# A change to a kernel

A Trainium2 kernel in Tile. Each change is traced through the code before it is run; then its result is given, and at the end why.

## The inputs

From the reference program:

~~~python
kernel_name = 'mk_seq_postln_d1_jaxref_r4_c9e7ab'
_drawn_inputs = setup_inputs
def setup_inputs(seed: int=0):
    np.random.seed(seed)
    _w = jnp.asarray
    def _L0_attn_setup():
        import jax, jax.numpy as jnp
        import numpy as np
        B, T, D_MODEL, D_STATE = (8, 512, 256, 64)
        key = jax.random.key(seed)
        ks = jax.random.split(key, 11)
        def lecun(k, shape):
            fan_in = shape[0]
            return jax.random.normal(k, shape, jnp.float32) / jnp.sqrt(jnp.float32(fan_in))
        return {'x': jax.random.normal(ks[0], (B, T, D_MODEL), jnp.float32), 'W_in': lecun(ks[1], (D_MODEL, D_STATE)), 'b_in': jnp.zeros((D_STATE,), jnp.float32), 'W_gate': lecun(ks[2], (D_MODEL, D_MODEL)), 'b_gate': jnp.zeros((D_MODEL,), jnp.float32), 'A': lecun(ks[3], (D_STATE, D_STATE)), 'Bm': lecun(ks[4], (D_STATE, D_STATE)), 'C': lecun(ks[5], (D_MODEL, D_STATE)), 'D': lecun(ks[6], (D_MODEL, D_STATE)), 'W_out': lecun(ks[7], (D_MODEL, D_MODEL)), 'b_out': jnp.zeros((D_MODEL,), jnp.float32)}
    _L0_attn_in = _L0_attn_setup()
    def _L0_ffn_setup():
        import jax, jax.numpy as jnp
        import numpy as np
        def _binarize(w):
            alpha = jax.lax.stop_gradient(jnp.mean(jnp.abs(w), axis=1, keepdims=True))
            bw = alpha * jnp.sign(w)
            return w + jax.lax.stop_gradient(bw - w)
        key = jax.random.key(seed)
        k1, k2, k3, k4, k5 = jax.random.split(key, 5)
        D, H = (256, 1024)
        x = jax.random.normal(k1, (64, 196, D), dtype=jnp.float32)
        w1 = jax.random.normal(k2, (H, D), dtype=jnp.float32) * 0.02
        b1 = jax.random.normal(k3, (H,), dtype=jnp.float32) * 0.02
        w2 = jax.random.normal(k4, (D, H), dtype=jnp.float32) * 0.02
        b2 = jax.random.normal(k5, (D,), dtype=jnp.float32) * 0.02
        return {'x': x, 'w1': w1, 'b1': b1, 'w2': w2, 'b2': b2}
    _L0_ffn_in = _L0_ffn_setup()
    _d = {'L0_attn_x': _L0_attn_in['x'], 'L0_attn_W_in': _L0_attn_in['W_in'], 'L0_attn_b_in': _L0_attn_in['b_in'], 'L0_attn_W_gate': _L0_attn_in['W_gate'], 'L0_attn_b_gate': _L0_attn_in['b_gate'], 'L0_attn_A': _L0_attn_in['A'], 'L0_attn_Bm': _L0_attn_in['Bm'], 'L0_attn_C': _L0_attn_in['C'], 'L0_attn_D': _L0_attn_in['D'], 'L0_attn_W_out': _L0_attn_in['W_out'], 'L0_attn_b_out': _L0_attn_in['b_out'], 'L0_ffn_w1': _L0_ffn_in['w1'], 'L0_ffn_b1': _L0_ffn_in['b1'], 'L0_ffn_w2': _L0_ffn_in['w2'], 'L0_ffn_b2': _L0_ffn_in['b2']}
    _x0 = _d['L0_attn_x']
    _d['L0_attn_x'] = jax.random.normal(jax.random.fold_in(jax.random.key(seed), 1), (2, 4096, 256), dtype=_x0.dtype)
    del _x0
    return _d
def setup_inputs(seed=0):
    import zlib
    import numpy as np
    out = dict(_drawn_inputs(seed))
    spreads = {'L0_attn_b_in': (0.0, 0.52), 'L0_attn_b_gate': (0.0, 0.727), 'L0_attn_b_out': (0.0, 0.1)}
    factors = {'L0_ffn_b1': 8.0, 'L0_ffn_b2': 2.923}
    for name, (base, spread) in spreads.items():
        noise = np.random.default_rng([zlib.crc32(name.encode()), seed]).standard_normal(out[name].shape)
        drawn = base * np.exp(spread * noise) if base else spread * noise
        out[name] = jnp.asarray(drawn.astype(out[name].dtype))
    for name, factor in factors.items():
        out[name] = (out[name] * factor).astype(out[name].dtype)
    return out
~~~

## The kernel

This version passes the check below.

~~~python
from contextlib import ExitStack
import concourse.bass as bass
import concourse.tile as tile
from concourse import mybir
from concourse._compat import with_exitstack
from concourse.masks import make_identity
FP = mybir.dt.float32
FR = mybir.dt.float32r
I32 = mybir.dt.int32
AF = mybir.ActivationFunctionType
ALU = mybir.AluOpType
AX = mybir.AxisListType
PSUM = bass.MemoryType.PSUM
P = 128
B, T, DM, S, H = 2, 4096, 256, 64, 1024
KD = DM // P
KH = H // P
SEG = 64
L = T // SEG
WARM = 48
N = 512
HN = N // 2
SPC = N // SEG
NC = L // SPC
TB = N // P
EPS = 1e-5
TOL = 2.0**-20
TGB = 9
XTB = 8
OB = 1
ROWS = (slice(0, S), slice(S, P))
@with_exitstack
def gated_recurrence_then_binary_ffn(
    ctx: ExitStack,
    tc: tile.TileContext,
    x: bass.AP,
    xT: bass.AP,
    W_in: bass.AP,
    b_in: bass.AP,
    W_gate: bass.AP,
    b_gate: bass.AP,
    AB: bass.AP,
    CD: bass.AP,
    W_out: bass.AP,
    b_out: bass.AP,
    w1: bass.AP,
    w1T: bass.AP,
    b1: bass.AP,
    w2T: bass.AP,
    b2: bass.AP,
    out: bass.AP,
):
    nc = tc.nc
    cp = ctx.enter_context(tc.tile_pool(name="const", bufs=1))
    xp = ctx.enter_context(tc.tile_pool(name="xin", bufs=2))
    wk = ctx.enter_context(tc.tile_pool(name="work", bufs=2))
    sm = ctx.enter_context(tc.tile_pool(name="small", bufs=4))
    p_s = ctx.enter_context(tc.tile_pool(name="p_s", bufs=1, space=PSUM))
    p_m = ctx.enter_context(tc.tile_pool(name="p_m", bufs=1, space=PSUM))
    p_1 = ctx.enter_context(tc.tile_pool(name="p_1", bufs=3, space=PSUM))
    p_2 = ctx.enter_context(tc.tile_pool(name="p_2", bufs=1, space=PSUM))
    st = [cp.tile([P, L + 1, SEG], FP, name=f"st{b}") for b in range(B)]
    h_of = [st[b][ROWS[b]] for b in range(B)]
    u_of = [st[b][ROWS[1 - b]] for b in range(B)]
    w_in = cp.tile([P, KD, S], FP, name="w_in")
    ab = cp.tile([P, B, S], FP, name="ab")
    cd = cp.tile([P, B, DM], FP, name="cd")
    w_gate = cp.tile([P, KD, DM], FP, name="w_gate")
    w_out = cp.tile([P, KD, DM], FP, name="w_out")
    sg1 = cp.tile([P, KD, H], FR, name="sg1")
    sg2 = cp.tile([P, KH, DM], FR, name="sg2")
    bin_c = cp.tile([P, 1], FP, name="bin_c")
    bg_c = cp.tile([P, KD], FP, name="bg_c")
    b1_c = cp.tile([P, KH], FP, name="b1_c")
    al1 = cp.tile([P, KH], FP, name="al1")
    al2 = wk.tile([P, 2, DM], FP, tag="y", name="al2", bufs=1)
    bo_r = cp.tile([P, DM], FP, name="bo_r")
    b2_r = cp.tile([P, DM], FP, name="b2_r")
    al2_r = cp.tile([P, DM], FP, name="al2_r")
    ident = cp.tile([P, P], FP, name="ident")
    ones = cp.tile([P, P], FP, name="ones")
    neg_half = cp.tile([P, TB], FP, name="neg_half")
    cnt = cp.tile([P, 2], FP, name="cnt")
    flag = cp.tile([1, 1], I32, name="flag")
    flag_f = cp.tile([1, 1], FP, name="flag_f")
    x_tiles = {}
    def load_xT(b, c):
        x_tiles[b, c] = xp.tile([P, KD, N], FP, tag="xt", name=f"xt{b}_{c}", bufs=XTB)
        nc.sync.dma_start(out=x_tiles[b, c], in_=xT[b, c])
    u_order = [(i + (L - WARM) // SPC) % NC for i in range(NC)]
    nc.scalar.dma_start(out=w_in, in_=W_in)
    for k in range(KD):
        for b in range(B):
            c = u_order[0]
            if k == 0:
                x_tiles[b, c] = xp.tile([P, KD, N], FP, tag="xt", name=f"xt{b}_{c}", bufs=XTB)
            nc.sync.dma_start(out=x_tiles[b, c][:, k, :], in_=xT[b, c][:, k, :])
    nc.scalar.dma_start(out=bin_c, in_=b_in)
    nc.scalar.dma_start(out=ab, in_=AB)
    nc.scalar.dma_start(out=bg_c, in_=b_gate)
    nc.scalar.dma_start(out=w_gate, in_=W_gate)
    for b in range(B):
        nc.gpsimd.memset(h_of[b][:, L - WARM, :], 0.0)
        nc.gpsimd.memset(h_of[b][:, 0, 0:1], 0.0)
    nc.gpsimd.memset(ones, 1.0)
    nc.gpsimd.memset(neg_half, -0.5)
    make_identity(nc, ident)
    nc.scalar.activation(flag_f, neg_half[0:1, 0:1], AF.Gelu)
    nc.vector.tensor_scalar(bg_c, bg_c, 0.5, None, ALU.mult)
    def u_chunk(c):
        ps = p_1.tile([P, N], FP, tag="h", name=f"ps_u{c}")
        for k in range(KD):
            for i in range(2):
                for b in range(B):
                    nc.tensor.matmul(
                        ps[ROWS[1 - b], bass.ts(i, HN)],
                        w_in[:, k, :],
                        x_tiles[b, c][:, k, bass.ts(i, HN)],
                        start=k == 0 and i == 0,
                        stop=k == KD - 1,
                        skip_group_check=True,
                    )
                if k == KD - 1 and i == 1:
                    for b in range(B):
                        r = ROWS[1 - b]
                        nc.vector.tensor_scalar(
                            u_of[b][:, bass.ts(c, SPC), :].rearrange("p j k -> p (j k)"),
                            ps[r, :],
                            bin_c[r, :],
                            None,
                            ALU.add,
                        )
                yield
    p_h = p_s.tile([P, SEG], FP, name="ps_s")
    def steps(j):
        for b in range(B):
            nc.tensor.matmul(
                p_h[ROWS[b], :], ab[:, b, :], st[b][:, j, :], start=True, stop=True
            )
        for b in range(B):
            nc.scalar.activation(h_of[b][:, j + 1, :], p_h[ROWS[b], :], AF.Tanh)
    def first_states():
        for b in range(B):
            nc.scalar.copy(h_of[b][:, 0, 1:SEG], h_of[b][:, L, 0 : SEG - 1])
    def compare():
        d = cp.tile([P, SEG - 1], FP, name="d")
        for b in range(B):
            r = ROWS[b]
            nc.vector.tensor_sub(d[r, :], h_of[b][:, L, 0 : SEG - 1], h_of[b][:, 0, 1:SEG])
        nc.vector.tensor_mul(d, d, d)
        nc.vector.tensor_scalar(d, d, TOL * TOL, None, ALU.is_le)
        nc.vector.tensor_reduce(cnt[:, 0:1], d, AX.X, ALU.add)
    def count():
        ps = p_1.tile([P, N], FP, tag="h", name="ps_cnt")
        nc.tensor.matmul(ps[0:1, 0:1], ones[:, 0:1], cnt[:, 0:1], start=True, stop=True)
        nc.vector.tensor_copy(flag, ps[0:1, 0:1])
    def load_weights():
        nc.sync.dma_start(out=cd, in_=CD)
        nc.sync.dma_start(out=w_out, in_=W_out)
        nc.sync.dma_start(out=bo_r, in_=b_out.partition_broadcast(P))
        nc.sync.dma_start(out=b2_r, in_=b2.partition_broadcast(P))
        nc.sync.dma_start(out=b1_c, in_=b1)
    def halve_weights():
        nc.vector.tensor_scalar(w_out, w_out, 0.5, None, ALU.mult)
        nc.vector.tensor_scalar(bo_r, bo_r, 0.5, None, ALU.mult)
    def signs(dst, src, nm):
        for i in range(2):
            neg = wk.tile([P, N], FP, tag="xlo", name=f"neg{nm}_{i}")
            nc.vector.tensor_scalar(neg, src[:, bass.ts(i, N)], 0.0, None, ALU.is_lt)
            nc.vector.scalar_tensor_tensor(
                dst[:, bass.ts(i, N)], src[:, bass.ts(i, N)], 0.0, neg, ALU.is_gt, ALU.subtract
            )
    w_tiles = {}
    def load_w(n):
        half = bass.ts(n % 2, KH // 2)
        if n < 2:
            t = wk.tile([P, H], FP, tag="h", name=f"w1t{n}")
            nc.sync.dma_start(out=t, in_=w1T[:, n, :])
            t2 = wk.tile([P, KH // 2, DM], FP, tag="xhi", name=f"w1n{n}")
            nc.sync.dma_start(out=t2, in_=w1[:, half, :])
            w_tiles[n] = t, t2
        else:
            t = wk.tile([P, KH // 2, DM], FP, tag="h", name=f"w2t{n}")
            nc.sync.dma_start(out=t, in_=w2T[:, half, :])
            w_tiles[n] = t, None
    def prepare_w(n):
        half = bass.ts(n % 2, KH // 2)
        t, t2 = w_tiles[n]
        if n < 2:
            nc.vector.tensor_reduce(al1[:, half], t2, AX.X, ALU.add, apply_absolute_value=True)
            nc.vector.tensor_scalar(al1[:, half], al1[:, half], 1.0 / DM, None, ALU.mult)
            signs(sg1[:, n, :], t, f"a{n}")
        else:
            nc.vector.tensor_reduce(
                al2[:, n % 2, :],
                t.rearrange("p j d -> p d j"),
                AX.X,
                ALU.add,
                apply_absolute_value=True,
            )
            signs(
                sg2[:, half, :].rearrange("p j d -> p (j d)"),
                t.rearrange("p j d -> p (j d)"),
                f"b{n}",
            )
    def mean_w2():
        ps = p_1.tile([P, N], FP, tag="h", name="ps_al2")
        for i in range(2):
            nc.tensor.matmul(ps[:, :DM], ones, al2[:, i, :], start=i == 0, stop=i == 1)
        nc.vector.tensor_scalar(al2_r, ps[:, :DM], 1.0 / H, None, ALU.mult)
        yield
    def stats(r, name, blocks=range(TB)):
        cut = slice(blocks[0], blocks[-1] + 1)
        bs = sm.tile([P, TB, 6], FP, tag="bs", name=f"bs_{name}")
        mv = sm.tile([P, TB, 2], FP, tag="mv", name=f"mv_{name}")
        rs = sm.tile([P, TB], FP, tag="rs", name=f"rs_{name}")
        for i in blocks:
            nc.vector.bn_stats(bs[:, i, :], r[:, i, :])
        for i in blocks:
            nc.vector.bn_aggr(mv[:, i, :], bs[:, i, :])
        nc.vector.tensor_scalar(rs[:, cut], mv[:, cut, 1], EPS, None, ALU.add)
        nc.gpsimd.tensor_tensor(rs[:, cut], rs[:, cut], neg_half[:, cut], ALU.pow)
        return mv, rs
    waiting = None
    def later(what, *args):
        if waiting is None:
            what(*args)
        else:
            waiting.append((what, args))
    class Chunk:
        def __init__(self, b, c, name, at=lambda a, b, c: a[b, c], x_tile=None):
            self.b, self.c, self.nm, self.at, self.xt = b, c, name, at, x_tile
        def load_x(self):
            self.xt = xp.tile([P, KD, N], FP, tag="xt", name=f"xt_{self.nm}", bufs=XTB)
            nc.sync.dma_start(out=self.xt, in_=self.at(xT, self.b, self.c))
        def load(self):
            b, c, nm = self.b, self.c, self.nm
            self.hu = xp.tile([P, N], FP, tag="hu", name=f"hu{nm}", bufs=3)
            for r, src in (
                (ROWS[b], h_of[b][:, bass.ds(c * SPC + 1, SPC), :]),
                (ROWS[1 - b], u_of[b][:, bass.ds(c * SPC, SPC), :]),
            ):
                nc.sync.dma_start(out=self.hu[r, :], in_=src.rearrange("p j k -> p (j k)"))
            self.xn = xp.tile([P, TB, DM], FP, tag="xn", name=f"xn{nm}", bufs=4)
            nc.sync.dma_start(out=self.xn, in_=self.at(x, b, c))
            nc.gpsimd.tensor_tensor(
                self.xn, self.xn, bo_r.unsqueeze(1).to_broadcast([P, TB, DM]), ALU.add
            )
        def gate(self):
            self.t = wk.tile([P, KD, N], FP, tag="tg", name=f"tg{self.nm}", bufs=TGB)
            for m in range(KD):
                ps = p_1.tile([P, N], FP, tag="h", name=f"ps_g{self.nm}_{m}")
                for k in range(KD):
                    for i in range(2):
                        nc.tensor.matmul(
                            ps[:, bass.ts(i, HN)],
                            w_gate[:, k, bass.ts(m, P)],
                            self.xt[:, k, bass.ts(i, HN)],
                            start=k == 0 and i == 0,
                            stop=k == KD - 1,
                            skip_group_check=True,
                        )
                        if k == KD - 1 and i == 1:
                            later(self.tanh, m, ps)
                        yield
        def tanh(self, m, ps):
            nc.scalar.activation(
                self.t[:, m, :], ps, AF.Tanh, bias=bg_c[:, m : m + 1], scale=0.5
            )
        def mix(self):
            nm, xt_ = self.nm, self.xt
            ps = p_m.tile([P, KD, N], FP, tag="m", name=f"ps_y{nm}")
            for m in range(KD):
                nc.tensor.matmul(
                    ps[:, m, :], cd[:, self.b, bass.ts(m, P)], self.hu, start=True, stop=True
                )
                if m < KD - 1:
                    yield
            d = wk.tile([P, KD, N], FP, tag="y", name=f"d{nm}", bufs=1)
            nc.vector.tensor_sub(d, ps, xt_)
            nc.vector.scalar_tensor_tensor(d, self.t, 1.0, d, ALU.add, ALU.mult)
            y = self.y = self.t
            nc.vector.scalar_tensor_tensor(y, xt_, 2.0, d, ALU.mult, ALU.add)
            yield
        def project(self, half, pool=p_m, tag="m"):
            nm = self.nm
            if half == 0:
                self.ps_z = pool.tile([P, TB, DM], FP, tag=tag, name=f"ps_z{nm}")
            last = (half + 1) * TB // 2 - 1
            for i in range(half * TB // 2, last + 1):
                for k in range(KD):
                    nc.tensor.matmul(
                        self.ps_z[:, i, :],
                        self.y[:, k, bass.ts(i, P)],
                        w_out[:, k, :],
                        start=k == 0,
                        stop=k == KD - 1,
                    )
                if i < last:
                    yield
            if half == 1:
                x1 = self.x1 = self.xn
                nc.vector.scalar_tensor_tensor(x1, self.xn, 2.0, self.ps_z, ALU.mult, ALU.add)
                self.st1 = stats(x1, f"a{nm}")
            yield
        def norm(self):
            mv, rs = self.st1
            nm = sm.tile([P, TB], FP, tag="nm", name=f"nm_{self.nm}")
            nc.vector.scalar_tensor_tensor(nm, mv[:, :, 0], -1.0, rs, ALU.mult, ALU.mult)
            for i in range(TB):
                r = self.x1[:, i, :]
                nc.scalar.activation(r, r, AF.Identity, bias=nm[:, i : i + 1], scale=rs[:, i : i + 1])
            yield
        def turn(self):
            nm = self.nm
            ps = p_m.tile([P, KD, N], FP, tag="m", name=f"ps_t{nm}")
            for k in range(KD):
                for i in range(TB):
                    nc.tensor.transpose(
                        ps[:, k, bass.ts(i, P)], self.x1[:, i, bass.ts(k, P)], ident
                    )
            self.hi = wk.tile([P, KD, N], FR, tag="xhi", name=f"xhi{nm}")
            self.lo = wk.tile([P, KD, N], FR, tag="xlo", name=f"xlo{nm}")
            nc.scalar.copy(self.hi, ps)
            nc.vector.tensor_sub(self.lo, ps, self.hi.bitcast(FP))
            nc.gpsimd.tensor_tensor(
                self.x1, self.x1, b2_r.unsqueeze(1).to_broadcast([P, TB, DM]), ALU.add
            )
            self.h = {}
            yield
        def up(self, g):
            nm = f"{self.nm}_{g}"
            h = wk.tile([P, 2, N], FP, tag="h", name=f"h{nm}")
            for i in range(2):
                j = 2 * g + i
                ps = p_1.tile([P, N], FP, tag="h", name=f"ps_h{nm}_{i}")
                for n, (k, part) in enumerate((k, p) for k in range(KD) for p in (self.hi, self.lo)):
                    nc.tensor.matmul(
                        ps,
                        sg1[:, k, bass.ts(j, P)],
                        part[:, k, :],
                        start=n == 0,
                        stop=n == 2 * KD - 1,
                    )
                nc.scalar.activation(
                    h[:, i, :],
                    ps,
                    AF.Gelu,
                    bias=b1_c[:, j : j + 1],
                    scale=al1[:, j : j + 1],
                )
                if i == 0:
                    yield
            hi = wk.tile([P, 2, N], FR, tag="hhi", name=f"hhi{nm}", bufs=3)
            nc.scalar.copy(hi, h)
            self.h[g] = h, hi
            yield
        def low(self, g):
            h, hi = self.h[g]
            lo = wk.tile([P, 2, N], FR, tag="hlo", name=f"hlo{self.nm}_{g}", bufs=3)
            nc.vector.tensor_sub(lo, h, hi.bitcast(FP))
            self.h[g] = hi, lo
            yield
        def down_part(self, j, tb):
            for part in self.h[j // 2]:
                nc.tensor.matmul(
                    self.ps_o[:, tb, :],
                    part[:, j % 2, bass.ts(tb, P)],
                    sg2[:, j, :],
                    start=j == 0 and part is self.h[j // 2][0] and tb % 2 == 0,
                    stop=j == KH - 1 and part is self.h[j // 2][1],
                    skip_group_check=True,
                )
        def scale(self, blocks=range(TB)):
            cut = slice(blocks[0], blocks[-1] + 1)
            self.o = wk.tile([P, TB, DM], FP, tag="o", name=f"o{self.nm}_{blocks[0]}", bufs=OB)
            row = al2_r.unsqueeze(1).to_broadcast([P, len(blocks), DM])
            nc.vector.tensor_tensor(self.o[:, cut, :], self.ps_o[:, cut, :], row, ALU.mult)
        def add(self, blocks=range(TB)):
            cut = slice(blocks[0], blocks[-1] + 1)
            nc.vector.tensor_add(self.x1[:, cut, :], self.x1[:, cut, :], self.o[:, cut, :])
            self.st2 = stats(self.x1, f"b{self.nm}_{blocks[0]}", blocks)
            yield
        def store(self, blocks=range(TB), of=None):
            cut = slice(blocks[0], blocks[-1] + 1)
            mv, rs = of or self.st2
            for i in blocks:
                r = self.x1[:, i, :]
                nc.vector.tensor_scalar(
                    r, r, mv[:, i, 0:1], rs[:, i : i + 1], ALU.subtract, ALU.mult
                )
            nc.sync.dma_start(
                out=self.at(out, self.b, self.c)[:, cut, :], in_=self.x1[:, cut, :]
            )
            yield
        def down(self, g):
            nm = self.nm
            if g == 0:
                self.ps_o = p_2.tile([P, TB, DM], FP, tag="o", name=f"ps_o{nm}")
            for i in range(2):
                for tb in range(TB):
                    self.down_part(2 * g + i, tb)
                if i == 0:
                    yield
            if g == KH // 2 - 1:
                self.scale()
            yield
        def down_end(self):
            for tb in range(TB):
                one = range(tb, tb + 1)
                for j in range(KH // 2, KH):
                    self.down_part(j, tb)
                self.scale(one)
                before = self.st2 if tb > 0 else None
                yield from self.add(one)
                if tb > 0:
                    yield from self.store(range(tb - 1, tb), before)
            yield from self.store(one)
        def redo(self):
            self.load_x()
            self.load()
            for what, n in (("gate", 0), ("mix", 0), ("project", 2), ("norm", 0), ("turn", 0)):
                for args in [(i,) for i in range(n)] or [()]:
                    for _ in getattr(self, what)(*args):
                        pass
            for g in range(KH // 2):
                for what in (self.up, self.low, self.down):
                    for _ in what(g):
                        pass
            for what in (self.add, self.store):
                for _ in what():
                    pass
    ch = [Chunk(b, c, f"{b}_{c}") for c in range(NC) for b in range(B)]
    COST = {"u": 430, "gate": 430, "mix": 860, "project": 860, "turn": 860, "up": 860, "down": 860}
    plan = [("warm", j) for j in range(L - WARM, L)] + [("main", j) for j in range(L)]
    done = 0
    since = 0
    have_u = set()
    def ready():
        return done < len(plan) and plan[done][1] // SPC in have_u
    def next_steps():
        nonlocal done
        kind, j = plan[done]
        if kind == "main" and j == 0:
            first_states()
        steps(j)
        done += 1
        if done == len(plan):
            compare()
        for what, args in waiting or ():
            what(*args)
        if waiting:
            waiting.clear()
    def emit(what, pieces, pace=2800):
        nonlocal since
        for _ in pieces:
            since += COST.get(what, 0)
            if since >= pace:
                since = min(since - pace, pace // 2)
                if ready():
                    next_steps()
    def do(i, what, *args, pace=2800):
        if not 0 <= i < len(ch):
            return
        if what == "load":
            need = WARM + (ch[i].c + 1) * SPC
            while done < need:
                next_steps()
            ch[i].load()
        elif what == "load_x":
            ch[i].load_x()
        else:
            emit(what, getattr(ch[i], what)(*args), pace)
    def do_u(c, pace):
        emit("u", u_chunk(c), pace)
        have_u.add(c)
    def do_gate(i, pace):
        ch[i].xt = ch[i].xt or x_tiles[ch[i].b, ch[i].c]
        emit("gate", ch[i].gate(), pace)
    def load_both(c):
        for b in range(B):
            load_xT(b, c)
    ET = mybir.EngineType
    with tc.manual_schedule(engines={ET.PE, ET.Activation, ET.DVE}):
        waiting = []
        load_both(3)
        do_u(2, 1 << 30)
        since = 0
        for n, (c, gates, load) in enumerate(
            [
                (3, (4,), (0,)),
                (4, (5,), (4, 5)),
                (5, (0,), (1,)),
                (6, (1,), (6,)),
                (7, (2,), (7,)),
                (0, (3,), ()),
                (1, (), ()),
            ]
        ):
            for m in load:
                load_both(m)
            if n == 1:
                load_weights()
            if 1 <= n < 5:
                load_w(n - 1)
            if n == 3:
                halve_weights()
            if 3 <= n < 7:
                prepare_w(n - 3)
            if n == 0:
                do_gate(gates[0], 583)
                do_u(c, 583)
            else:
                do_u(c, 583)
                for g in gates:
                    do_gate(g, 583)
        do(6, "load_x")
        do(7, "load_x")
        do(8, "load_x")
        do(0, "load")
        do(1, "load")
        do_gate(6, 583)
        emit("", mean_w2())
        do(0, "mix", pace=800)
        do_gate(7, 583)
        do(1, "mix", pace=800)
        do(0, "project", 0, pace=800)
        do(0, "project", 1, pace=800)
        do(1, "project", 0, p_2, "o", pace=800)
        do(1, "project", 1, pace=800)
        do_gate(8, 583)
        while waiting:
            next_steps()
        waiting = None
        do(0, "norm")
        do(2, "load")
        do(0, "turn", pace=800)
        for i in (4, 5):
            do(i, "load_x")
        for c in range(len(ch)):
            do(c + 6, "load_x")
            do(c, "up", 0)
            do(c, "low", 0)
            do(c - 1, "down", 2)
            do(c + 3, "load")
            do(c + 1, "norm")
            do(c + 2, "mix")
            do(c, "up", 1)
            do(c - 1, "down", 3)
            do(c + 1, "turn")
            do(c, "low", 1)
            do(c - 1, "add")
            if c >= 4:
                do(c + 5, "gate")
            do(c, "up", 2)
            do(c, "low", 2)
            do(c - 1, "store")
            do(c, "down", 0)
            do(c + 2, "project", 0)
            do(c, "up", 3)
            do(c, "down", 1)
            do(c, "low", 3)
            do(c + 2, "project", 1)
            if c == len(ch) - 4:
                count()
        do(len(ch) - 1, "down_end")
    hs = [cp.tile([P, L + 1], FP, name=f"hs{b}") for b in range(B)]
    met = nc.values_load(flag, min_val=0, max_val=B * S * (SEG - 1))
    with tc.If(met < B * S * (SEG - 1)):
        for b in range(B):
            nc.vector.memset(hs[b][ROWS[b], L : L + 1], 0.0)
        with tc.For_i(0, SEG, 1) as k:
            for b in range(B):
                nc.vector.tensor_copy(hs[b][ROWS[b], 0:1], hs[b][ROWS[b], L : L + 1])
                nc.vector.tensor_copy(
                    hs[b][ROWS[1 - b], 0:L].unsqueeze(2), u_of[b][:, 0:L, bass.ds(k, 1)]
                )
            for j in range(L):
                for b in range(B):
                    nc.tensor.matmul(
                        p_h[ROWS[b], 0:1], ab[:, b, :], hs[b][:, j : j + 1], start=True, stop=True
                    )
                for b in range(B):
                    nc.scalar.activation(hs[b][ROWS[b], j + 1 : j + 2], p_h[ROWS[b], 0:1], AF.Tanh)
            for b in range(B):
                nc.vector.tensor_copy(
                    h_of[b][:, 1 : L + 1, bass.ds(k, 1)], hs[b][ROWS[b], 1 : L + 1].unsqueeze(2)
                )
        for b in range(B):
            with tc.For_i(0, NC, 1) as c:
                again = Chunk(b, c, f"{b}_s", lambda a, b, c: a[b, bass.ds(c, 1)].squeeze(0))
                again.redo()
def kernel(**inputs):
    import numpy as np
    import concourse.bacc as bacc
    from concourse.bass_utils import run_bass_kernel_spmd
    v = {k.removeprefix("L0_"): np.asarray(a) for k, a in inputs.items()}
    rows = lambda a, n: np.ascontiguousarray(a.reshape(n, P, -1).transpose(1, 0, 2))
    both = lambda a, b: np.stack([np.concatenate([a, b], 0), np.concatenate([b, a], 0)], 1)
    xs = v["attn_x"].reshape(B, SEG, L, DM).transpose(0, 2, 1, 3).reshape(B, NC, N, DM)
    arrays = {
        "x": xs.reshape(B, NC, TB, P, DM).transpose(0, 1, 3, 2, 4),
        "xT": xs.reshape(B, NC, N, KD, P).transpose(0, 1, 4, 3, 2),
        "W_in": rows(v["attn_W_in"], KD),
        "b_in": np.concatenate([v["attn_b_in"]] * 2).reshape(P, 1),
        "W_gate": rows(v["attn_W_gate"], KD),
        "b_gate": v["attn_b_gate"].reshape(KD, P).T,
        "AB": both(v["attn_A"], v["attn_Bm"]),
        "CD": both(v["attn_C"].T, v["attn_D"].T),
        "W_out": rows(v["attn_W_out"], KD),
        "b_out": v["attn_b_out"],
        "w1": rows(v["ffn_w1"], KH),
        "w1T": rows(v["ffn_w1"].T, KD),
        "b1": v["ffn_b1"].reshape(KH, P).T,
        "w2T": rows(v["ffn_w2"].T, KH),
        "b2": v["ffn_b2"],
    }
    arrays = {f"in_{k}": np.ascontiguousarray(a) for k, a in arrays.items()}
    nc = bacc.Bacc("TRN2", target_bir_lowering=False, num_devices=1)
    args = [
        nc.dram_tensor(k, a.shape, mybir.dt.from_np(a.dtype), kind="ExternalInput").ap()
        for k, a in arrays.items()
    ]
    args.append(nc.dram_tensor("out_y", (B, NC, P, TB, DM), FP, kind="ExternalOutput").ap())
    with tile.TileContext(nc) as tc:
        gated_recurrence_then_binary_ffn(tc, *args)
    r = run_bass_kernel_spmd(nc, [arrays], core_ids=[0])
    y = r.results[0]["out_y"].transpose(0, 1, 3, 2, 4).reshape(B, L, SEG, DM)
    return np.ascontiguousarray(y.transpose(0, 2, 1, 3).reshape(B, T, DM))
~~~

## The check

Each version is built for the chip and then run in the instruction-level simulator with its race detector on. The run must end, and the outputs must be finite and agree with the reference within bounds. A version can fail by a data race, a semaphore race, a deadlock, NaN or inf, wrong values, a read of memory that it has not written, or a refusal by the build. The simulator fills memory that was never written with NaN and refuses most reads of bytes that still belong to an earlier tile. Tile gives a tile its slot at its first write; tiles of one tag take their slots in the order in which the code first writes them, while other ready work may be reordered; a deadlock over slots is found when the kernel is built.

## Change 1, to the kernel above

~~~diff
--- before.py
+++ after.py
@@ -447,6 +447,9 @@
         done += 1
         if done == len(plan):
             compare()
+        if done == WARM + SPC:
+            for b in range(B):
+                ch[b].load()
         for what, args in waiting or ():
             what(*args)
         if waiting:
@@ -480,6 +483,7 @@
     def load_both(c):
         for b in range(B):
             load_xT(b, c)
+    EARLY = 500
     ET = mybir.EngineType
     with tc.manual_schedule(engines={ET.PE, ET.Activation, ET.DVE}):
         waiting = []
@@ -493,8 +497,8 @@
                 (5, (0,), (1,)),
                 (6, (1,), (6,)),
                 (7, (2,), (7,)),
-                (0, (3,), ()),
-                (1, (), ()),
+                (0, (), ()),
+                (1, (3,), ()),
             ]
         ):
             for m in load:
@@ -508,33 +512,31 @@
             if 3 <= n < 7:
                 prepare_w(n - 3)
             if n == 0:
-                do_gate(gates[0], 583)
-                do_u(c, 583)
+                do_gate(gates[0], EARLY)
+                do_u(c, EARLY)
             else:
-                do_u(c, 583)
+                do_u(c, EARLY)
                 for g in gates:
-                    do_gate(g, 583)
-        do(6, "load_x")
-        do(7, "load_x")
-        do(8, "load_x")
-        do(0, "load")
-        do(1, "load")
-        do_gate(6, 583)
-        emit("", mean_w2())
-        do(0, "mix", pace=800)
-        do_gate(7, 583)
-        do(1, "mix", pace=800)
-        do(0, "project", 0, pace=800)
-        do(0, "project", 1, pace=800)
-        do(1, "project", 0, p_2, "o", pace=800)
-        do(1, "project", 1, pace=800)
-        do_gate(8, 583)
+                    do_gate(g, EARLY)
+        for i in (6, 7, 8):
+            do(i, "load_x")
+        do_gate(6, EARLY)
+        assert done >= WARM + SPC
+        do(0, "mix", pace=850)
+        do_gate(7, 850)
+        do(1, "mix", pace=850)
+        do(0, "project", 0, p_2, "o", pace=850)
+        do(0, "project", 1, pace=850)
+        do(1, "project", 0, pace=850)
+        do(0, "norm")
+        do(1, "project", 1, pace=850)
+        do_gate(8, 850)
         while waiting:
             next_steps()
         waiting = None
-        do(0, "norm")
         do(2, "load")
-        do(0, "turn", pace=800)
+        do(0, "turn", pace=850)
+        emit("", mean_w2())
         for i in (4, 5):
             do(i, "load_x")
         for c in range(len(ch)):
~~~

### Trace

1. The diff, in order.
- `next_steps` gains `if done == WARM + SPC:` with `ch[b].load()`: tags "hu" (bufs=3) and "xn" (bufs=4), sync DMAs, one GpSimd add each.
- `EARLY = 500` replaces 583 as the pace.
- Gate 3 moves from after u chunk 0 to after u chunk 1: p_1 tag "h" (3 slots), wk tag "tg".
- Explicit loads of 0 and 1 go; an `assert done >= WARM + SPC` comes in.
- `emit("", mean_w2())` moves from before `do(0, "mix")` to after `do(0, "turn")`: p_1 tag "h", and it reads `al2`.
- `project` of chunk 0 moves to p_2 tag "o", that of chunk 1 to p_m tag "m".
- `norm` of chunk 0 moves before the second half of `project` of chunk 1; paces go from 800 to 850.

2. Does `done` reach 56 before the assert? Sizes: L=64, SPC=8, WARM=48, 112 steps in all. A u chunk has 4 pieces, a gate 8, each costing 430. At pace 500, `since` runs 430 (no step), 860→250 (step), 680→180, 610→110, 540→40, 470 (no step), 900→250. Pieces 1, 6, 11, ... attempt no step; the others do.
- n=0, pieces 1–12: 9 attempts, but only chunk 2 is in `have_u`, so `done`=8.
- n=1: 18. n=2: 27. n=3: 37. n=4: 47, each within its `have_u` limit.
- n=5, pieces 61–64: piece 62 gives 48; 63 and 64 need chunk 0 and are not ready.
- n=6, pieces 65–76: steps at 65, 67–70 and 72–75, so `done`=57; 56 is met at piece 74.
- Gate 6, pieces 77–84: `done`=64.
The assert holds, and the equality is met exactly once.

3. Do the early loads read unwritten bytes? When `done` becomes 56, main steps j=0..7 have been emitted, so `h_of` rows 1..8 are written. The load takes `bass.ds(c * SPC + 1, SPC)`, rows 1..8, and u rows 0..7 from chunk 0, whose adds end at piece 64. `bo_r` is loaded at n=1 and halved at n=3. The GpSimd add works on SBUF only, which the engine can reach. `do(2, "load")` needs 64 and takes the third "hu" slot. Closed.

4. Can a deferred tanh starve the three p_1 slots? `later` holds a gate's PSUM until the next `next_steps`. Gate halves end at pieces 4, 8, 20, 24, 32, 36, 44, 48, 56, 60, 72, 76, 80 and 84. Of these only 36, 56 and 76 attempt no step; the flush comes at 37, 57 and 77. The not-ready pieces 12, 63 and 64 have no tanh pending. At most one finished gate tile waits, so the fourth allocation never precedes the first one's release in ACT order. Gates 7 and 8 at pace 850 step on every second piece, with the ends of both halves among them. Closed.

5. The xt slots: chunks 0 and 1 hold four until their mixes; the others are freed by u chunks 6 and 7. Gate 3 uses chunk 1's tile, loaded at n=2. `load_x` of 6, 7 and 8 takes three of the four freed slots. No new pressure.

6. Moved `mean_w2`: who owns the slot of `al2`? The line is `al2 = wk.tile([P, 2, DM], FP, tag="y", name="al2", bufs=1)`. In `mix`: `d = wk.tile([P, KD, N], FP, tag="y", name=f"d{nm}", bufs=1)`. Both come from `wk`, tag "y", with a single slot. First writes: `al2` by `nc.vector.tensor_reduce(al2[:, n % 2, :], ...)` in `prepare_w(2)` at n=5 (then `prepare_w(3)` at n=6); `d` of chunk 0 by `nc.vector.tensor_sub(d, ps, xt_)` in `do(0, "mix")`. So `al2` owns the slot when `d` wants it.

7. When is `al2` released? Only after all its accessors. Its readers are the two matmuls `nc.tensor.matmul(ps[:, :DM], ones, al2[:, i, :], ...)` in `mean_w2`. Before the change these were emitted ahead of mix 0. Now they come after `mix` 0, gate 7, `mix` 1, both projects, gate 8, the remaining steps and the transposes of `turn` 0.

8. Can PE run them early? The region is `tc.manual_schedule(engines={ET.PE, ET.Activation, ET.DVE})`, so PE keeps the written order; the Trainium skill's TensorE page also states that matmuls start and complete in program order, with only weight loads pulled ahead. Follow the chain:
- `tensor_sub(d0, ...)` on DVE needs slot "y", hence the release of `al2`.
- That release needs the `mean_w2` matmuls on PE.
- Those stand behind `project` 0 on PE, whose matmuls read `self.y[:, k, ...]`.
- `self.y` of chunk 0 is written by `scalar_tensor_tensor(y, xt_, 2.0, d, ...)`, after `tensor_sub` of the same `d0`.
The cycle is DVE sub → slot → `mean_w2` on PE → project 0 on PE → y on DVE → the same sub. No second slot exists, and the diff alters neither tile line.

9. Does anything else break the ring? `al2_r`, the result, is first needed in `scale` in the later loop, so the move is harmless as dataflow; only the slot matters. Delaying the first write of `al2` is impossible, since `prepare_w(2)` and `prepare_w(3)` are written at n=5 and 6 on a manually ordered DVE. The ring stands on every schedule.

10. Remaining places. `ps_z` of chunk 0 in p_2 is `[P, TB, DM]`, 4 KiB, two banks, the same size as `ps_o`, and is read before `down` needs the slot. `ps_z` of chunk 1 takes p_m after the mix 1 `tensor_sub` has read its tile; `turn` 0 follows it in order. `norm` 0 uses `st1` from `project(0, 1)`, already emitted. None of these adds a fault.

11. Weighing: loads, pacing, p_1 and PSUM moves close by count. The reordered `mean_w2` leaves `al2` in the one "y" slot that mix 0 must have before PE can arrive at the reader. The forecast is a deadlock over slots, certain and found at the build, before any value is computed.

Verdict before the run: it deadlocks (chance of passing: 3 in 100).

### Result

The version deadlocked.

~~~text
DeadlockException: Deadlock detected!
Tile xn0_2_1089 (needed by I-1090, InstDMACopy from kernel.py::245) is waiting for a slot of tag 'xn' of pool 'xin' (bufs=4); all of that tag's slots are held by xn0_0_597, xn0_1_835, xn1_0_603, xn1_1_886.
Tile d0_0_667 (needed by I-668, InstTensorTensor from kernel.py::280) is waiting for a slot of tag 'y' of pool 'work' (bufs=1); all of that tag's slots are held by al2_92.
Tile hu0_2_1086 (needed by I-1088, InstDMACopy from kernel.py::243) is waiting for a slot of tag 'hu' of pool 'xin' (bufs=3); all of that tag's slots are held by hu0_1_832, hu1_0_600, hu1_1_883.
Tile ps_y1_0_704 (needed by I-705, InstMatmult from kernel.py::274) is waiting for a slot of tag 'm' of pool 'p_m' (bufs=1); all of that tag's slots are held by ps_y0_0_660.
Tile xt_1_3_1043 (needed by I-1044, InstDMACopy from kernel.py::235) is waiting for a slot of tag 'xt' of pool 'xin' (bufs=8); all of that tag's slots are held by xt0_0_143, xt0_1_284, xt1_0_145, xt1_1_286, xt_0_2_860, xt_0_3_864, xt_0_4_616, xt_1_2_862.
If the tiles on a line above must be live at the same time, raise bufs= for their tag or give some of them another tag.
  line 627, in kernel: with tile.TileContext(nc) as tc:
~~~

## Trying a fix

Steps 6 to 8 found this fault: `d0_0_667` (I-668) waits on tag 'y', bufs=1, held by `al2_92`. A repair must put the readers of `al2` ahead of mix 0; moving `mean_w2` back does so without more SBUF.

~~~diff
--- before.py
+++ after.py
@@ -523,4 +523,5 @@
         do_gate(6, EARLY)
         assert done >= WARM + SPC
+        emit("", mean_w2())
         do(0, "mix", pace=850)
         do_gate(7, 850)
@@ -537,5 +538,4 @@
         do(2, "load")
         do(0, "turn", pace=850)
-        emit("", mean_w2())
         for i in (4, 5):
             do(i, "load_x")
~~~

Both matmuls that read `al2` now precede mix 0 on PE, and `prepare_w(3)` precedes them, so the 'y' slot is released before `d` of chunk 0 needs it. The p_1 slot is safe: gate 6 ends on piece 84, which steps and flushes its tanh. `mean_w2` costs 0, so pacing is unchanged. The counts of the early loads and swapped PSUM tags close, so a hidden second fault is unlikely. Chance of passing: 91 in 100.

The patched version passed the check.

The run confirms that `mean_w2` before mix 0 cures the deadlock for the check; the patched version was not run on a chip. Early loads, paces and PSUM tags passed together and are not proven singly. It gives up the later place of `mean_w2`. "must put the readers of `al2` ahead of mix 0" is too strong: moving `al2` to another tag with a free slot also breaks the cycle.

## Why change 1 failed

A slot is freed only after all accessors of its tile. Where one tag has a single slot and an engine keeps its written order, the old tile's last reader has to be written ahead of any work on that engine that waits for the new tile. Before the change, `emit("", mean_w2())` stood before `do(0, "mix")`, which protected the shared slot; the change put its matmuls behind mix 1 and project 0 on PE, which wait on the `tensor_sub` that needs the slot.

On a chip. The build stops while the instructions are being ordered, so no program exists and nothing reaches a chip.

The trace in hindsight. The forecast was right; steps 6 to 8 decided it. The message also shows PE stopping earlier than the chain's project 0, at I-705 of mix 1, for the "m" slot; its holder `ps_y0_0_660` is read by the same waiting `tensor_sub`, so the cycle already closes there. Two false items: step 1's line that `EARLY = 500` replaces 583 as the pace is wrong for gates 7 and 8, which went from 583 to 850; and step 7 puts "the remaining steps" ahead of `mean_w2`, but `done` is 84 of 112 after gate 8, no tanh is then waiting, so `while waiting` runs no step, and `turn` 0 brings it only to 85. The recounts in step 2 (`done` 8, 18, 27, 37, 47, 48, 57, 64) and step 4 (pieces 36, 56, 76) hold. The failing run left the pacing and early loads open; the patched version passed with them, but that does not test each alone.

To carry over. When a reader of a tile is moved later in a manually ordered kernel, check every tile that shares its tag and slot count: if one of them is first written before the moved reader, and the engine's written order puts the reader behind work that needs that tile while no other slot of the tag is free, the slot can never be freed.
